# A change to a kernel

A Trainium2 kernel in raw Bass. Each change is traced through the code before it is run; then its result is given, and at the end why.

## The inputs

From the reference program:

~~~python
kernel_name = 'mk_seq_postln_d1_jaxref_r4_864b27'
_drawn_inputs = setup_inputs
def setup_inputs(seed: int=0):
    np.random.seed(seed)
    _w = jnp.asarray
    def _L0_attn_setup():
        import jax, jax.numpy as jnp
        import numpy as np
        B, L, DM = (4, 512, 256)
        key = jax.random.key(seed)
        ks = jax.random.split(key, 13)
        n = lambda k, shape, s=1.0: jax.random.normal(k, shape, dtype=jnp.float32) * s
        W_SCALE = 0.02
        K_SCALE = 0.02
        return {'u': n(ks[0], (B, L, DM)), 'Wq': n(ks[1], (DM, DM), W_SCALE), 'bq': n(ks[2], (DM,), W_SCALE), 'Wk': n(ks[3], (DM, DM), W_SCALE), 'bk': n(ks[4], (DM,), W_SCALE), 'Wv': n(ks[5], (DM, DM), W_SCALE), 'bv': n(ks[6], (DM,), W_SCALE), 'k_kernel': n(ks[7], (DM, L), K_SCALE), 'k_D': n(ks[8], (DM,)), 'ssm_kernel': n(ks[9], (DM, L), K_SCALE), 'D': n(ks[10], (DM,)), 'Wo': n(ks[11], (DM, DM), W_SCALE), 'bo': n(ks[12], (DM,), W_SCALE)}
    _L0_attn_in = _L0_attn_setup()
    def _L0_ffn_setup():
        import jax, jax.numpy as jnp
        import numpy as np
        import math
        BETA = 0.9
        THRESHOLD = 1.0
        NUM_STEPS = 5
        ALPHA = 2.0
        @jax.custom_vjp
        def spike_fn(u):
            return (u > 0).astype(u.dtype)
        def _spike_fwd(u):
            return (spike_fn(u), u)
        def _spike_bwd(u, g):
            s = jnp.pi / 2.0 * ALPHA * u
            return (g * (ALPHA / 2.0) / (1.0 + s * s),)
        spike_fn.defvjp(_spike_fwd, _spike_bwd)
        key = jax.random.key(seed)
        k1, k2, k3 = jax.random.split(key, 3)
        n_embd = 256
        x = jax.random.normal(k1, (4, 512, n_embd), dtype=jnp.float32)
        W_fc = jax.random.normal(k2, (4 * n_embd, n_embd), dtype=jnp.float32) / math.sqrt(n_embd)
        W_proj = jax.random.normal(k3, (n_embd, 4 * n_embd), dtype=jnp.float32) / math.sqrt(4 * n_embd)
        return {'x': x, 'W_fc': W_fc, 'W_proj': W_proj}
    _L0_ffn_in = _L0_ffn_setup()
    _d = {'L0_attn_u': _L0_attn_in['u'], 'L0_attn_Wq': _L0_attn_in['Wq'], 'L0_attn_bq': _L0_attn_in['bq'], 'L0_attn_Wk': _L0_attn_in['Wk'], 'L0_attn_bk': _L0_attn_in['bk'], 'L0_attn_Wv': _L0_attn_in['Wv'], 'L0_attn_bv': _L0_attn_in['bv'], 'L0_attn_k_kernel': _L0_attn_in['k_kernel'], 'L0_attn_k_D': _L0_attn_in['k_D'], 'L0_attn_ssm_kernel': _L0_attn_in['ssm_kernel'], 'L0_attn_D': _L0_attn_in['D'], 'L0_attn_Wo': _L0_attn_in['Wo'], 'L0_attn_bo': _L0_attn_in['bo'], 'L0_ffn_W_fc': _L0_ffn_in['W_fc'], 'L0_ffn_W_proj': _L0_ffn_in['W_proj']}
    _x0 = _d['L0_attn_u']
    _d['L0_attn_u'] = jax.random.normal(jax.random.fold_in(jax.random.key(seed), 1), (16, 512, 256), dtype=_x0.dtype)
    del _x0
    return _d
def setup_inputs(seed=0):
    import zlib
    import numpy as np
    out = dict(_drawn_inputs(seed))
    spreads = {}
    factors = {'L0_attn_bq': 8.0,
     'L0_attn_bk': 8.0,
     'L0_attn_bv': 8.0,
     'L0_attn_k_kernel': 5.25,
     'L0_attn_k_D': 2.704,
     'L0_attn_ssm_kernel': 5.227}
    for name, (base, spread) in spreads.items():
        noise = np.random.default_rng([zlib.crc32(name.encode()), seed]).standard_normal(out[name].shape)
        drawn = base * np.exp(spread * noise) if base else spread * noise
        out[name] = jnp.asarray(drawn.astype(out[name].dtype))
    for name, factor in factors.items():
        out[name] = (out[name] * factor).astype(out[name].dtype)
    return out
~~~

## The kernel

This version passes the check below. Parts that the changes do not touch are left out, as marked.

~~~python
from contextlib import ExitStack
import concourse.bass as bass
from concourse import mybir
ALU = mybir.AluOpType
ACT = mybir.ActivationFunctionType
F32 = mybir.dt.float32
F16 = mybir.dt.float16
BF16 = mybir.dt.bfloat16
I32 = mybir.dt.int32
AX = mybir.AxisListType
P = 128
B, L, D, F = 16, 512, 256, 1024
NI = L // P
DT = D // P
FT = F // P
TOK = B * L
COL = NI * B
CH = 32
NC = D // CH
G = 8
GPC = CH // G
NG = D // G
HG = G // 2
HP = P // 2
QP = P // 4
ROWS = P + D * 2 * L
NCOPY = 16
# ... lines 28 to 30 left out
NU = 8
UP = TOK // NU
BOTH = 4
PIECES = 2
# ... lines 35 to 60 left out
def build(nc, uT, u, wcat, wk_n, wv_n, bias, bo, k1, k2, kd1, kd2, woT, wfT, wpT, out):
    theta = spike_thresholds()
    STAIRS = 2 * len(theta)
    w16_dram = nc.dram_tensor("w16_dram", [P, NC, 2, DT * 3 * CH], F16, kind="Internal").ap()
    ksplit_dram = nc.dram_tensor("ksplit_dram", [2, D * 2 * L], F16, kind="Internal").ap()
    kpad_dram = nc.dram_tensor("kpad_dram", [2, NCOPY, ROWS], F16, kind="Internal").ap()
    with ExitStack() as ctx:
        def sb(name, shape, dt):
            return ctx.enter_context(nc.sbuf_tensor(name, shape, dt))
        def sem(name):
            return ctx.enter_context(nc.semaphore(name))
# ... lines 72 to 76 left out
        u_maxima = sb("u_maxima", [P, NU + 2], F32)
# ... lines 78 to 91 left out
        arena = sb("arena", [P, 628 * KB // 4], F32)
# ... lines 93 to 99 left out
        u16 = part(64, F16, "p (a t n) -> p a t n", a=2, t=DT)
# ... lines 101 to 106 left out
        causal = part(0.25, F16)
        zeros = part(0.25, F16)
        bias_b = part(3, F32, "p (c s d) -> p c s d", c=NC, s=3)
        T = part(6 * 8, F16, "p (k c a n) -> p k c a n", k=6, c=HG, a=2)
# ... lines 111 to 116 stand in the diff
        k_st = part(8, F32, "p (c t n) -> p c t n", c=2, t=DT)
        ksplit = part(8, F16, "p (c t a n) -> p c t a n", c=2, t=DT, a=2)
        w_st = part(6, F32, "p (c x) -> p c x", c=NC)
        wn_st = part(4, F32, "p (c t n) -> p c t n", c=2, t=DT)
# ... lines 121 to 157 left out
        ld_k, ld_w, ld_b, ld_wf, ld_wp, ld_wo = (sem(n) for n in ("ld_k", "ld_w", "ld_b", "ld_wf", "ld_wp", "ld_wo"))
        ld_u = [sem(f"ld_u{n}") for n in range(NU)]
        id_zero, id_done, part_max_done, all_max_done = (
            sem(n) for n in ("id_zero", "id_done", "part_max_done", "all_max_done"))
        u_maxima_done, u_max_done, scales1, scale_u, scales2 = (
            sem(n) for n in ("u_maxima_done", "u_max_done", "scales1", "scale_u", "scales2"))
        part_max2_done, all_max2_done, scales3 = (sem(n) for n in ("part_max2_done", "all_max2_done", "scales3"))
        vlink = sem("vlink")
        w_scaled, w_hi, w_lo, f_hi, f_lo = (sem(n) for n in ("w_scaled", "w_hi", "w_lo", "f_hi", "f_lo"))
        u_hi, u_lo, u_scaled, u_lo_pool = (sem(n) for n in ("u_hi", "u_lo", "u_scaled", "u_lo_pool"))
# ... lines 168 to 175 stand in the diff
            sem(n) for n in ("c1_copied_dve", "c1_half", "c2_half", "c2_widened"))
        ld_wcur = [sem(f"ld_wcur{r}") for r in range(2)]
        proj, proj_read, ktmp_ready, k_hi, k_lo = (sem(n) for n in ("proj", "proj_read", "ktmp_ready", "k_hi", "k_lo"))
        kv_ready, kv_hi, kv_lo, y_ready = (sem(n) for n in ("kv_ready", "kv_hi", "kv_lo", "y_ready"))
        ld_u_seq = [sem(f"ld_u_seq{n}") for n in range(2)]
        u_bo_ready, y_seq_ready, y_turned, yT_ready, wo_done = (
            sem(n) for n in ("u_bo_ready", "y_seq_ready", "y_turned", "yT_ready", "wo_done"))
        sum1_ready, moments1_ready, root1_ready, shift1_ready, x1_ready = (
            sem(n) for n in ("sum1_ready", "moments1_ready", "root1_ready", "shift1_ready", "x1_ready"))
        sum2_ready, moments2_ready, root2_ready, shift2_ready, out_ready = (
            sem(n) for n in ("sum2_ready", "moments2_ready", "root2_ready", "shift2_ready", "out_ready"))
        moments = [sem(f"moments{n}") for n in range(2)]
        var_eps_ready = [sem(f"var_eps_ready{n}") for n in range(2)]
        x_turned, x_hi, x_lo, up_done, relu_ready = (
            sem(n) for n in ("x_turned", "x_hi", "x_lo", "up_done", "relu_ready"))
        square_ready, h_hi, h_lo, down_done, stair, counts_turned = (
            sem(n) for n in ("square_ready", "h_hi", "h_lo", "down_done", "stair", "counts_turned"))
        stored = [sem(f"stored{n}") for n in range(2)]
# ... lines 194 to 197 left out
        POOL_PIECES = (5, 7)
        def quarter_of(a, quarter):
            return a.rearrange("p (m b) -> p m b", b=B)[:, :, 4 * quarter:4 * quarter + 4]
        def dense(a):
# ... lines 202 to 226 stand in the diff
                for s in range(PAIR):
                    step(s, pair * PAIR, True)
            last = (NC // 2 - 1) * PAIR
            for s in range(PAIR):
                step(s, last, s < GPC)
        @block.sync
        def _(sp):
            for c, k in enumerate((k1, k2)):
                sp.dma_start(k_st[:, c], k.rearrange("(t p) n -> p t n", p=P)).then_inc(ld_k, 16)
            sp.dma_start(w_st, wcat).then_inc(ld_w, 16)
            for c, w in enumerate((wk_n, wv_n)):
                sp.dma_start(wn_st[:, c], w.rearrange("(t p) n -> p t n", p=P)).then_inc(ld_w, 16)
            for n in range(NU):
                sp.dma_start(u_st[:, :, n * UP:(n + 1) * UP],
                             uT.rearrange("(t p) n -> p t n", p=P)[:, :, n * UP:(n + 1) * UP]).then_inc(ld_u[n], 16)
            def spread(g):
                at, n = g * SLICE, SLICE // 16
                for conv in range(2):
                    src = ksplit_dram[conv, at:at + SLICE].rearrange("(r n) -> r n", n=n)
                    dst = kpad_dram[conv, :, P + at:P + at + SLICE].rearrange("k (r n) -> r k n", n=n)
                    sp.dma_start(dst, src.unsqueeze(1).to_broadcast([16, NCOPY, n])).then_inc(kpad_out[g % NKP], 16)
            def load_windows(conv, half, g):
                row = HG * 2 * L
# ... lines 250 to 264 stand in the diff
                             ).then_inc(ld_wcur[r], 16)
            sp.wait_ge(w16_out, 16)
            load_w(0, 0)
            load_w(1, 1)
            sp.wait_ge(kpad_zero, 1)
            sp.dma_start(kpad_dram[:, :, 0:P].rearrange("c k n -> (c k) n"), zeros[0:2 * NCOPY, :]).then_inc(kpad_head, 16)
            sp.wait_ge(ksplit_out, 32)
            for g in range(3):
                spread(g)
            sp.wait_ge(kpad_head, 16)
            for conv, g in ((0, 0), (0, 1), (1, 0)):
                for half in range(2):
# ... lines 277 to 288 stand in the diff
                    sp.wait_ge(proj, GPC * (chunk - 1))
# ... lines 290 to 309 stand in the diff
                    sp.dma_start(wp_st, wpT.rearrange("(t p) n -> p t n", p=P)).then_inc(ld_wp, 16)
            sp.dma_start(wo, woT.rearrange("(t p) n -> p t n", p=P)).then_inc(ld_wo, 16)
            sp.dma_start(bo_b[:, 0:D], bo.partition_broadcast(P)).then_inc(ld_wo, 16)
            sp.wait_ge(c2_half, 2 * (NG - 1))
            def load_u(b, r):
                sp.dma_start(u_bo[:, r], u[bass.ds(b * NI, NI)].rearrange("i p n -> p i n")).then_inc(ld_u_seq[r], 16)
            def store(b, r):
                sp.wait_ge(out_ready, b + 1)
                sp.dma_start(out[bass.ds(b * NI, NI)].rearrange("i p n -> p i n"), out_buf[:, r]).then_inc(stored[r], 16)
            def next_u(b, r):
                sp.wait_ge(sum1_ready, b - 1)
# ... lines 321 to 324 left out
            with sp.Fori(0, B // 2 - 2) as pair:
# ... lines 326 to 334 left out
            for r in range(2):
                sp.wait_ge(stored[r], 16 * (B // 2))
        @block.scalar
        def _(act):
# ... lines 339 to 362 left out
            for n in range(NU):
                piece, hi = u_st[:, :, n * UP:(n + 1) * UP], u16[:, 0, :, n * UP:(n + 1) * UP]
                if n in POOL_PIECES:
                    nc.scalar.activation(piece, piece, ACT.Copy, scale=d_scale[:, 0:1]).then_inc(u_scaled, 1)
                    act.wait_ge(u_scaled, POOL_PIECES.index(n) + 1)
# ... lines 368 to 370 left out
            def k_part(quarter, r, n):
                act.wait_ge(ktmp_ready, n + 1)
                nc.scalar.activation(quarter_of(k16[:, r, 0], quarter), dense(ktmp[:, quarter % 2]), ACT.Copy
                                     ).then_inc(k_hi, 1)
            def copy_windows(s, g, half):
                act.wait_ge(c1_masked, 2 * g + half + 1)
                nc.scalar.activation(*shifted(windows1_of(s, half)), ACT.Copy).then_inc(c1_copied, 1)
# ... lines 378 to 390 stand in the diff
                k_part(quarter, 0, quarter)
                if quarter < 2:
                    copy_windows(0, 0, quarter)
            with act.Fori(0, NC // 2 - 1) as pair:
                for s in range(PAIR):
                    step(s, pair * PAIR, True)
            for s in range(PAIR):
                step(s, NG - PAIR, s < GPC)
# ... lines 399 to 411 left out
            def hidden_relu(i, f):
                act.wait_ge(up_done, i * FT + f + 1)
                if not isinstance(i, int) or i >= 1:
# ... lines 415 to 420 left out
            def body(i, r, left, turn=None):
                first = isinstance(i, int) and i == 0
                if not first:
# ... lines 424 to 431 left out
                if left:
                    if not first:
# ... lines 434 to 436 left out
                if not first:
# ... lines 438 to 440 left out
            act.wait_ge(y_ready, NG)
# ... lines 442 to 461 left out
        def _(pool):
            nc.gpsimd.memset(ident[:, :], 0.0).then_inc(id_zero, 1)
            nc.gpsimd.memset(zeros, 0.0).then_inc(kpad_zero, 1)
            nc.gpsimd.memset(causal, 1.0).then_inc(id_zero, 1)
# ... lines 466 to 468 left out
            nc.gpsimd.affine_select(out=ident[:, :], in_=ident[:, :], compare_op=ALU.not_equal, fill=1.0,
                                    base=0, pattern=[[-1, P]], channel_multiplier=1).then_inc(id_done, 1)
            nc.gpsimd.affine_select(out=causal, in_=causal, compare_op=ALU.is_ge, fill=0.0,
                                    base=0, pattern=[[1, P]], channel_multiplier=-1).then_inc(id_done, 1)
# ... lines 473 to 475 left out
            nc.gpsimd.partition_all_reduce(all_max[:, 0:NST], part_max[:, 0:NST], P, bass.bass_isa.ReduceOp.max
# ... lines 477 to 484 left out
            nc.gpsimd.partition_all_reduce(u_max[:, :], u_maxima[:, NU:NU + 1], P, bass.bass_isa.ReduceOp.max
                                           ).then_inc(u_max_done, 1)
            def k_part(quarter, r, n):
                pool.wait_ge(k_hi, n + 1)
# ... lines 489 to 499 stand in the diff
                nc.gpsimd.tensor_tensor(u16[:, 1, :, cols], u_st[:, :, cols], u16[:, 0, :, cols], ALU.subtract
                                        ).then_inc(u_lo_pool, 1)
            for n in POOL_PIECES:
                split_u(n)
            for quarter in range(GPC):
                k_part(quarter, 0, quarter)
            phase1(pool, step)
            pool.wait_ge(part_max2_done, 1)
            nc.gpsimd.partition_all_reduce(all_max[:, cF:cF + 3], part_max[:, cF:cF + 3], P, bass.bass_isa.ReduceOp.max
                                           ).then_inc(all_max2_done, 1)
            def gather(i, r):
                if not isinstance(i, int) or i >= 2:
                    pool.wait_ge(y_turned, i - 1)
                nc.gpsimd.tensor_copy(y_seq[:, r], y_by_token[:, :, :, bass.ds(i, 1)].rearrange("p i d b -> p i (d b)")
                                      ).then_inc(y_seq_ready, 1)
            def add_bo(i, r, nth):
                pool.wait_ge(ld_u_seq[r], 16 * nth)
                nc.gpsimd.tensor_tensor(u_bo[:, r], u_bo[:, r],
                                        bo_b[:, 0:D].unsqueeze(1).to_broadcast([P, NI, D]), ALU.add
# ... lines 519 to 531 left out
            pool.wait_ge(y_ready, NG)
# ... lines 533 to 537 left out
            def body(i, r, nth, left, first=False):
# ... lines 539 to 542 left out
                if not first:
                    root(1, i - 1)
                if left > 1:
                    add_bo(i + 2, r, nth)
# ... lines 547 to 557 left out
        def _(pe):
            def project(quarter, r, n, banks=PA, before=0):
                if not isinstance(n, int) or n > before:
                    pe.wait_ge(proj_read, n - before)
                for b in range(4 * quarter, 4 * quarter + 4):
                    for i in range(NI):
                        o = banks[:, i, b % 4 * P:b % 4 * P + 3 * CH]
                        tok = b * L + i * P
                        k = 0
                        for t in range(DT):
                            for x, w in ((0, 0), (0, 1), (1, 0)):
                                last = nc.tensor.matmul(o, u16[:, x, t, tok:tok + P],
# ... lines 570 to 572 left out
                last.then_inc(proj, 1)
            def convolve(conv, out, data, windows_of, nth, done):
                for half in range(2):
                    if conv == 0 and isinstance(nth, int) and nth > NG - GPC:
                        pe.wait_ge(*((c1_copied_dve, nth - (NG - GPC)) if half else (c1_copied, nth + NG - GPC)))
                    else:
                        pe.wait_ge((c1_copied, c2_copied)[conv], 2 * nth + half - 1)
                    for c in range(HG):
                        ch = half * HG + c
                        k = 0
# ... lines 583 to 589 stand in the diff
                                                        start=(k == 0), stop=(k == 3 * NI - 1))
                                k += 1
                    last.then_inc(done, 1)
            pe.wait_ge(ld_wcur[0], 16)
            for quarter in range(GPC):
                pieces = (quarter + 1) * NU // GPC
                by_pool = sum(n < pieces for n in POOL_PIECES)
                pe.wait_ge(u_lo, pieces - by_pool)
                if by_pool:
                    pe.wait_ge(u_lo_pool, by_pool)
                project(quarter, 0, quarter, PAS[quarter % 2], 1)
            def conv1(s, g, k_ready):
                pe.wait_ge(k_lo, k_ready)
                if not isinstance(g, int) or g >= 2:
# ... lines 604 to 616 stand in the diff
                    if s % GPC == 0:
                        pe.wait_ge(ld_wcur[(s // GPC + 1) % 2], (pair + s // GPC + 1) * 16)
                    project(s % GPC, (s // GPC + 1) % 2, g + GPC, PA, int(first))
                if first:
                    pe.wait_ge(proj_read, GPC)
                conv1(s, g, base + (s // GPC + 1) * GPC)
                if not first:
                    conv2((s - 1) % PAIR, g - 1)
            for s in range(PAIR):
                step(s, 0, True, 0, s == 0)
            for pair in range(1, NC // 2):
                for s in range(PAIR):
                    step(s, pair * PAIR, pair < NC // 2 - 1 or s < GPC, pair)
            conv2(PAIR - 1, NG - 1)
# ... lines 631 to 636 left out
            def turn_y(i, r):
                pe.wait_ge(y_seq_ready, i + 1)
                if not isinstance(i, int) or i >= 2:
# ... lines 640 to 642 left out
            def project_out(i):
                pe.wait_ge(yT_ready, i + 1)
                if not isinstance(i, int) or i >= 1:
                    pe.wait_ge(sum1_ready, i)
                if not isinstance(i, int) or i >= 3:
# ... lines 648 to 658 left out
            def up(i, r, parts):
                pe.wait_ge(x_hi, i + 1)
                pe.wait_ge(x_lo, i + 1)
                for f in parts:
                    if not (isinstance(i, int) and i == 0 and f < 2):
# ... lines 664 to 671 left out
            def down_part(t, f, h, w, first, last):
                return nc.tensor.matmul(PD[:, t], wp16[:, w, f, t * P:(t + 1) * P], h16[:, h, f], start=first, stop=last)
            def down_first(i):
                if not isinstance(i, int) or i >= 1:
# ... lines 676 to 731 left out
        def _(dve):
# ... lines 733 to 737 left out
            def pow2(dst, inv, src, tmp):
                link(nc.vector.tensor_scalar(tmp, src, 1e-12, None, ALU.max))
                link(nc.vector.tensor_scalar(tmp.bitcast(I32), tmp.bitcast(I32), 0x7F800000, None, ALU.bitwise_and))
                link(nc.vector.tensor_scalar(dst.bitcast(I32), tmp.bitcast(I32), -1.0, float(268 << 23),
                                             ALU.mult, ALU.add))
                link(nc.vector.tensor_scalar(inv.bitcast(I32), dst.bitcast(I32), -1.0, float(254 << 23),
                                             ALU.mult, ALU.add))
            nc.vector.memset(T[HP:P].rearrange("p k c a n -> p (k c a) n")[:, :, 0:HP], 0.0).then_inc(t_zero, 1)
            nc.vector.memset(T[QP:HP, 4:6].rearrange("p k c a n -> p (k c a) n")[:, :, 0:QP], 0.0).then_inc(t_zero, 1)
# ... lines 747 to 771 left out
            for n in range(NU):
                dve.wait_ge(ld_u[n], 16)
                max_abs(u_maxima[:, n:n + 1], u_st[:, :, n * UP:(n + 1) * UP])
            nc.vector.tensor_reduce(u_maxima[:, NU:NU + 1], u_maxima[:, 0:NU], AX.X, ALU.max).then_inc(u_maxima_done, 1)
# ... lines 776 to 778 left out
            link(nc.vector.tensor_scalar(scratch[:, 0:1], u_max[:, :], all_max[:, cLV:cLV + 1], all_max[:, cBV:cBV + 1],
                                         ALU.mult, ALU.add))
            link(nc.vector.tensor_scalar(data_max[:, 1:2], u_max[:, :], all_max[:, cLK:cLK + 1], all_max[:, cBK:cBK + 1],
                                         ALU.mult, ALU.add))
            link(nc.vector.tensor_scalar(data_max[:, 2:3], data_max[:, 1:2], all_max[:, cL1:cL1 + 1], scratch[:, 0:1],
                                         ALU.mult, ALU.mult))
            pow2(d_scale[:, 1:3], d_unscale[:, 1:3], data_max[:, 1:3], scratch[:, 1:3])
            uw = read_factor[:, 1:2]
            link(nc.vector.tensor_tensor(uw, d_unscale[:, 0:1], w_unscale[:, cW:cW + 1], ALU.mult))
            nc.vector.tensor_tensor(read_factor[:, 0:1], uw, d_scale[:, 1:2], ALU.mult)
            link(nc.vector.tensor_scalar(scratch[:, 0:1], d_scale[:, 2:3], d_unscale[:, 1:2], w_unscale[:, cK1:cK1 + 1], ALU.mult, ALU.mult))
            link(nc.vector.tensor_tensor(read_factor[:, 2:3], scratch[:, 0:1], uw, ALU.mult))
            nc.vector.tensor_scalar(read_factor[:, 3:4], d_unscale[:, 2:3], w_unscale[:, cK2:cK2 + 1], uw, ALU.mult, ALU.mult)
            nc.vector.tensor_scalar(bias_b[:, :, 1:3], bias_b[:, :, 1:3], d_scale[:, 0:1], w_scale[:, cW:cW + 1],
                                    ALU.mult, ALU.mult)
            nc.vector.tensor_scalar(bias_b[:, :, 0], bias_b[:, :, 0], d_scale[:, 1:2], None, ALU.mult
                                    ).then_inc(scales2, 1)
            dve.wait_ge(scales2, 1)
            def split_u(n):
                dve.wait_ge(u_hi, n + 1)
                cols = slice(n * UP, (n + 1) * UP)
                nc.vector.scalar_tensor_tensor(u16[:, 1, :, cols], u_st[:, :, cols], d_scale[:, 0:1], u16[:, 0, :, cols],
                                               ALU.mult, ALU.subtract).then_inc(u_lo, 1)
            def read_projection(quarter, r, n, chunk, banks=PA):
                dve.wait_ge(proj, n + 1)
                if not isinstance(n, int) or n >= 2:
                    dve.wait_ge(k_lo, n - 1)
                tiles = banks.rearrange("p i (b x) -> p x (i b)", b=4)
# ... lines 807 to 813 stand in the diff
                        nc.vector.scalar_tensor_tensor(dst.rearrange("p (d i) b -> p d (i b)", i=NI), src, read_factor[:, 0:1], bb,
                                                       ALU.mult, ALU.add).then_inc(ktmp_ready, 1)
                    else:
                        last = nc.vector.tensor_tensor(dst.rearrange("p (d i) b -> p d i b", i=NI),
                                                       src.rearrange("p d (i b) -> p d i b", b=4),
                                                       bb.rearrange("p d (i b) -> p d i b", b=4), ALU.add)
                last.then_inc(proj_read, 1)
            def mask(conv, s, g, half):
# ... lines 822 to 834 stand in the diff
                if isinstance(g, int) and g >= NG - GPC:
# ... lines 836 to 849 stand in the diff
                for n in range(quarter * NU // GPC, (quarter + 1) * NU // GPC):
                    if n not in POOL_PIECES:
                        split_u(n)
                if quarter == 0:
                    dve.wait_ge(u_lo, 2)
                if quarter == 1:
                    windows1(0, 0)
# ... lines 857 to 862 stand in the diff
            nc.vector.memset(T3[QP:HP].rearrange("p k c a n -> p (k c a) n")[:, :, 0:QP], 0.0).then_inc(t3_zero, 1)
            def times_v(s, g, n):
                dve.wait_ge(c1_half, 2 * g + 2)
                dve.wait_ge(proj_read, n)
                v = vbuf[:, s // GPC, group_of(s):group_of(s) + GC]
                nc.vector.scalar_tensor_tensor(v, PC1[:, s % 2], read_factor[:, 2:3], v, ALU.mult, ALU.mult
                                               ).then_inc(kv_ready, 1)
            def times_q(s, g):
                dve.wait_ge(c2_half, 2 * g + 2)
                q = qy[:, bass.ds(g * GC, GC)]
                nc.vector.scalar_tensor_tensor(q, PC2[:, s % 2], read_factor[:, 3:4], q, ALU.mult, ALU.mult
# ... lines 874 to 892 stand in the diff
                for s in range(PAIR):
                    step(s, pair * PAIR, True, pair * 2)
            for s in range(PAIR):
                step(s, NG - PAIR, s < GPC, NC - 2)
                if s == GPC - 1:
                    nc.vector.memset(T2[HP:P].rearrange("p k c a n -> p (k c a) n")[:, :, 0:HP], 0.0
                                     ).then_inc(t_zero, 1)
                    nc.vector.memset(T2[QP:HP].rearrange("p k c a n -> p (k c a) n")[:, :, 0:QP], 0.0
                                     ).then_inc(t_zero, 1)
                    dve.wait_ge(t_zero, 4)
# ... lines 903 to 914 stand in the diff
            b32 = relu_scale[:, :].bitcast(I32)
            link(nc.vector.tensor_scalar(b32, w_scale[:, cH:cH + 1].bitcast(I32), 1, None, ALU.logical_shift_right))
            link(nc.vector.tensor_scalar(b32, b32, float(127 << 22), None, ALU.add))
            link(nc.vector.tensor_scalar(b32, b32, 0x7F800000, None, ALU.bitwise_and))
            link(nc.vector.tensor_scalar(read_factor[:, 4:5], relu_scale[:, :], w_unscale[:, cF:cF + 1], 1.0 / X1S, ALU.mult, ALU.mult))
            link(nc.vector.tensor_scalar(scratch[:, 0:1], relu_scale[:, :], relu_scale[:, :], w_scale[:, cP:cP + 1], ALU.mult, ALU.mult))
            for n, edge in enumerate(theta):
                last = nc.vector.tensor_scalar(stair_at[:, n:n + 1], scratch[:, 0:1], edge, None, ALU.mult)
            last.then_inc(scales3, 1)
            dve.wait_ge(f_hi, 1)
            nc.vector.scalar_tensor_tensor(wf16[:, 1], wf_st, w_scale[:, cF:cF + 1], wf16[:, 0],
                                           ALU.mult, ALU.subtract).then_inc(f_lo, 1)
            dve.wait_ge(f_hi, 2)
            nc.vector.scalar_tensor_tensor(wp16[:, 1], wp_st, w_scale[:, cP:cP + 1], wp16[:, 0],
                                           ALU.mult, ALU.subtract).then_inc(f_lo, 1)
# ... lines 930 to 939 left out
            def norm_shift(half, i):
                dve.wait_ge((root1_ready, root2_ready)[half], i + 1)
                nc.vector.scalar_tensor_tensor(neg_mean[:, half], mean_var[:, half, :, 0], -1.0, inv_root[:, half], ALU.mult, ALU.mult
                                               ).then_inc((shift1_ready, shift2_ready)[half], 1)
            def first_sum(i, r):
                dve.wait_ge(wo_done, i + 1)
                dve.wait_ge(u_bo_ready, i + 1)
                if not isinstance(i, int) or i >= 1:
# ... lines 948 to 951 left out
            def split_x(i, r):
                dve.wait_ge(x_hi, i + 1)
                nc.vector.scalar_tensor_tensor(x16[:, r, 1], PT, X1S, x16[:, r, 0], ALU.mult, ALU.subtract
                                               ).then_inc(x_lo, 1)
            def square(i, f):
                dve.wait_ge(relu_ready, i * FT + f + 1)
                if not (isinstance(i, int) and i == 0 and f < 4):
                    dve.wait_ge(h_lo, i * FT + f - 3)
                nc.vector.tensor_tensor(h_square[:, f % 4], relu_h[:, f], relu_h[:, f], ALU.mult).then_inc(square_ready, 1)
# ... lines 961 to 970 left out
            def second_sum(i, r, first):
                dve.wait_ge(counts_turned, i + 1)
                if not first:
                    dve.wait_ge(out_ready, i)
                nc.vector.scalar_tensor_tensor(x2.rearrange("p i n -> p (i n)"), PN.rearrange("p i n -> p (i n)"), 1.0 / len(theta),
                                               x1[:, r].rearrange("p i n -> p (i n)"), ALU.mult, ALU.add
# ... lines 977 to 1029 left out
~~~

## The check

Each version is built for the chip and then run in the instruction-level simulator with its race detector on. The run must end, and the outputs must be finite and agree with the reference within bounds. A version can fail by a data race, a semaphore race, a deadlock, NaN or inf, wrong values, a read of memory that it has not written, or a refusal by the build. The simulator fills memory that was never written with NaN and refuses most reads of bytes that still belong to an earlier tile.

## Change 1, to the kernel above

~~~diff
--- before.py
+++ after.py
@@ -111,6 +111,7 @@
         at[0] = 48 * KB
         T2 = part(2 * 8, F16, "p (k c a n) -> p k c a n", k=2, c=HG, a=2)
         T3 = qy[:, (NC - 2) * CH * COL:].bitcast(F16).rearrange("p (k c a n) -> p k c a n", k=2, c=HG, a=2)
+        T4 = u16[:, :, :, 0:TOK // GPC].rearrange("p k t (c n) -> p k t c n", n=L)
         at[0] = 0
         w16 = part(6, F16, "p (c a x) -> p c a x", c=NC, a=2)
         at[0] = kv_at
@@ -168,8 +169,9 @@
         kpad_zero, kpad_hi, kpad_lo, kpad_head, ksplit_out, w16_out = (
             sem(n) for n in ("kpad_zero", "kpad_hi", "kpad_lo", "kpad_head", "ksplit_out", "w16_out"))
         kpad_out = [sem(f"kpad_out{n}") for n in range(NKP)]
-        t_in = [sem(f"t_in{n}") for n in range(10)]
-        t3_zero = sem("t3_zero")
+        t_in = [sem(f"t_in{n}") for n in range(4)]
+        t2_in = [sem(f"t2_in{n}") for n in range(8)]
+        t3_zero, t4_zero = (sem(n) for n in ("t3_zero", "t4_zero"))
         t_zero, c1_masked, c2_masked, c1_copied, c2_copied = (
             sem(n) for n in ("t_zero", "c1_masked", "c2_masked", "c1_copied", "c2_copied"))
         c1_copied_dve, c1_half, c2_half, c2_widened = (
@@ -202,25 +204,35 @@
             return a.rearrange("p (m b) -> p m b", b=4)
         def group_of(s):
             return (s % GPC) * GC
-        IN_T, IN_T2, IN_T3 = range(3)
-        def place_of(g):
-            if g % 2 and g < NG - 3 * GPC:
-                return IN_T3
-            return IN_T2 if g % 2 == 0 and g >= NG - GPC else IN_T
-        def prepared_ahead(g):
-            return g <= NG - 3 * GPC or g >= NG - GPC
-        def users_of(place, g):
-            return [n for n in range(g) if place_of(n) == place]
+        BASE, LATE, QUERY, TOKENS = range(4)
+        QUERY_UNTIL = NG - 3 * GPC
+        TOKENS_FROM = NG - 2 * GPC
+        def slot_of(g, half):
+            if g >= TOKENS_FROM:
+                return ((LATE if g >= NG - GPC else TOKENS, half) if g % 2 == 0 else (BASE, half))
+            if g < QUERY_UNTIL:
+                return (QUERY, half) if g % 2 else (BASE, half)
+            three = ((BASE, 0), (BASE, 1), (QUERY, 1))
+            return three[(2 * (g - QUERY_UNTIL) + half) % 3]
+        SLOTS = [(place, half) for place in range(4) for half in range(2)]
+        USES = {slot: [(g, h) for g in range(NG) for h in range(2) if slot_of(g, h) == slot] for slot in SLOTS}
+        def use_before(g, half):
+            uses = USES[slot_of(g, half)]
+            n = uses.index((g, half))
+            return uses[n - 1] if n else None
         def windows1_of(s, half):
             return T[:, s % 2 * 2 + half]
         def windows2_of(g, half):
-            return (T[:, 4 + half], T2[:, half], T3[:, half])[place_of(g)]
+            place, nth = slot_of(g, half)
+            if place == TOKENS:
+                return T4[:, nth].rearrange("p t (c a) n -> p t (c a) n", a=2)
+            t = (T[:, 4 + nth], T2[:, nth], T3[:, nth])[place]
+            return t.rearrange("p (t c) a n -> p t (c a) n", t=2)
         def shifted(windows):
             t = windows.rearrange("p c a n -> p (c a) n")
             return t[HP:P, :, HP:L], t[0:HP, :, 0:L - HP]
-        def shifted_quarter(windows):
-            t = windows.rearrange("p c a n -> p (c a) n")
-            return t[QP:HP, :, QP:L], t[0:QP, :, 0:L - QP]
+        def widened(windows, n):
+            return windows[n:2 * n, :, :, n:L], windows[0:n, :, :, 0:L - n]
         PAIR = 2 * GPC
         def phase1(eng, step):
             with eng.Fori(0, NC // 2 - 1) as pair:
@@ -250,15 +262,24 @@
                 first = kpad_dram[conv, 0, P + (2 * g + half) * row:]
                 if conv == 0 and half == 0:
                     sp.wait_ge(kpad_out[g % NKP], 32 * (g // NKP + 1))
-                slot = 4 + 2 * place_of(g) + half if conv else g % 2 * 2 + half
-                windows = windows2_of(g, half) if conv else windows1_of(g, half)
-                parts, pieces = (QP, 1) if conv else (HP, PIECES)
-                run, c = row // pieces, HG // pieces
-                for n in range(pieces):
-                    sp.dma_start(windows[0:parts, n * c:(n + 1) * c].rearrange("p c a n -> p (c a n)"),
-                                 bass.AP(first.tensor, first.offset + n * run,
-                                         [[ROWS - parts // NCOPY, NCOPY], [-1, parts // NCOPY], [1, run]])
-                                 ).then_inc(t_in[slot], 16)
+                run, c = row // PIECES, HG // PIECES
+                if conv:
+                    place, nth = slot_of(g, half)
+                    for n in range(PIECES if place == TOKENS else 1):
+                        windows, size = windows2_of(g, half)[0:QP], run
+                        if place == TOKENS:
+                            windows = windows[:, n].rearrange("p c n -> p (c n)")
+                        else:
+                            windows, size = windows.rearrange("p t c n -> p (t c n)"), row
+                        sp.dma_start(windows, bass.AP(first.tensor, first.offset + n * run,
+                                                      [[ROWS - QP // NCOPY, NCOPY], [-1, QP // NCOPY], [1, size]])
+                                     ).then_inc(t2_in[2 * place + nth], 16)
+                else:
+                    for n in range(PIECES):
+                        sp.dma_start(windows1_of(g, half)[0:HP, n * c:(n + 1) * c].rearrange("p c a n -> p (c a n)"),
+                                     bass.AP(first.tensor, first.offset + n * run,
+                                             [[ROWS - HP // NCOPY, NCOPY], [-1, HP // NCOPY], [1, run]])
+                                     ).then_inc(t_in[g % 2 * 2 + half], 16)
             def load_w(chunk, r):
                 sp.dma_start(wcur[:, r].rearrange("p a t x -> p (a t x)"),
                              w16_dram[:, bass.ds(chunk, 1)].rearrange("p c a x -> p (c a x)")
@@ -277,12 +298,23 @@
                     load_windows(conv, half, g)
             for g in range(3, AHEAD):
                 spread(g)
-            def load_windows2(g):
-                earlier = users_of(place_of(g), g)
-                for half in range(2):
-                    if earlier:
-                        sp.wait_ge(c2_half, 2 * earlier[-1] + half + 1)
-                    load_windows(1, half, g)
+            def load_windows2(g, half):
+                if use_before(g, half):
+                    g0, h0 = use_before(g, half)
+                    sp.wait_ge(c2_half, 2 * g0 + h0 + 1)
+                elif slot_of(g, half)[0] == QUERY:
+                    sp.wait_ge(u_lo, NU - len(POOL_PIECES))
+                    sp.wait_ge(u_lo_pool, len(POOL_PIECES))
+                elif slot_of(g, half)[0] == TOKENS:
+                    sp.wait_ge(proj, GPC * (NC - 1) + 1)
+                elif slot_of(g, half)[0] == LATE:
+                    sp.wait_ge(proj, GPC * NC)
+                    sp.wait_ge(c2_half, 2 * (NG - GPC - 2) + 2)
+                load_windows(1, half, g)
+            def loaded_at(g, half):
+                if use_before(g, half):
+                    return max(g - 1, use_before(g, half)[0] + 1)
+                return 0 if slot_of(g, half)[0] == QUERY else TOKENS_FROM if slot_of(g, half)[0] == TOKENS else g - 1
             for s in range(NG):
                 chunk = s // GPC + 2
                 if s % GPC == 0 and chunk < NC:
@@ -290,20 +322,17 @@
                     load_w(chunk, chunk % 2)
                 if s + AHEAD < NG:
                     spread(s + AHEAD)
-                if s == 0:
-                    sp.wait_ge(u_lo, NU - len(POOL_PIECES))
-                    sp.wait_ge(u_lo_pool, len(POOL_PIECES))
-                    load_windows2(1)
+                second = [(g, half) for g in range(1, NG) for half in range(2) if loaded_at(g, half) == s]
+                for g, half in second:
+                    if not use_before(g, half) and slot_of(g, half)[0] != LATE:
+                        load_windows2(g, half)
                 if s + 2 < NG:
                     for half in range(2):
                         sp.wait_ge(c1_half, 2 * s + half + 1)
                         load_windows(0, half, s + 2)
-                if not prepared_ahead(s):
-                    load_windows2(s)
-                if s and s + 1 < NG and prepared_ahead(s + 1):
-                    if s == NG - GPC - 1:
-                        sp.wait_ge(proj, GPC * NC)
-                    load_windows2(s + 1)
+                for g, half in second:
+                    if use_before(g, half) or slot_of(g, half)[0] == LATE:
+                        load_windows2(g, half)
                 if s == NG - 3:
                     sp.dma_start(wf_st, wfT.rearrange("(t p) n -> p t n", p=P)).then_inc(ld_wf, 16)
                 if s == NG - 2:
@@ -378,13 +407,13 @@
             def step(s, base, more):
                 if not (isinstance(base, int) and base + s == NG - 1):
                     copy_windows(s + 1, base + s + 1, 0)
-                    if not (isinstance(base, int) and base + s + 1 >= NG - GPC):
-                        copy_windows(s + 1, base + s + 1, 1)
-                if more:
-                    k_part(s % GPC, (s // GPC + 1) % 2, base + s + GPC)
                 act.wait_ge(kv_ready, base + s + 1)
                 nc.scalar.activation(kv16[:, s % 2, 0], vbuf[:, s // GPC, group_of(s):group_of(s) + GC], ACT.Copy
                                      ).then_inc(kv_hi, 1)
+                if more:
+                    k_part(s % GPC, (s // GPC + 1) % 2, base + s + GPC)
+                if not (isinstance(base, int) and base + s + 1 >= NG - GPC):
+                    copy_windows(s + 1, base + s + 1, 1)
             act.wait_ge(ksplit_out, 32)
             act.wait_ge(w_lo, 1)
             for quarter in range(GPC):
@@ -489,11 +518,11 @@
                 nc.gpsimd.tensor_tensor(quarter_of(k16[:, r, 1], quarter), dense(ktmp[:, quarter % 2]),
                                         quarter_of(k16[:, r, 0], quarter), ALU.subtract).then_inc(k_lo, 1)
             def step(s, base, more):
-                if more:
-                    k_part(s % GPC, (s // GPC + 1) % 2, base + s + GPC)
                 pool.wait_ge(kv_hi, base + s + 1)
                 nc.gpsimd.tensor_tensor(kv16[:, s % 2, 1], vbuf[:, s // GPC, group_of(s):group_of(s) + GC],
                                         kv16[:, s % 2, 0], ALU.subtract).then_inc(kv_lo, 1)
+                if more:
+                    k_part(s % GPC, (s // GPC + 1) % 2, base + s + GPC)
             def split_u(n):
                 pool.wait_ge(u_hi, n + 1)
                 cols = slice(n * UP, (n + 1) * UP)
@@ -583,7 +612,7 @@
                         for delta in range(NI):
                             cols = (NI - delta) * B
                             for tp, xp in ((0, 0), (0, 1), (1, 0)):
-                                win = windows_of(half)[:, c, tp]
+                                win = windows_of(half, c, tp)
                                 last = nc.tensor.matmul(out[:, ch * COL + delta * B:(ch + 1) * COL],
                                                         win[:, delta * P:(delta + 1) * P],
                                                         data(xp, ch)[:, 0:cols],
@@ -604,13 +633,14 @@
                     pe.wait_ge(kv_ready, g - 1)
                 convolve(0, PC1[:, s % 2], lambda a, ch: k16[:, s // GPC, a,
                                                              group_of(s) + ch * COL:group_of(s) + (ch + 1) * COL],
-                         lambda half: windows1_of(s, half), g + 1, c1_half)
+                         lambda half, c, a: windows1_of(s, half)[:, c, a], g + 1, c1_half)
             def conv2(s, g):
                 pe.wait_ge(kv_lo, g + 1)
                 if not isinstance(g, int) or g >= 2:
                     pe.wait_ge(y_ready, g - 1)
                 convolve(1, PC2[:, s % 2], lambda a, ch: kv16[:, s % 2, a, ch * COL:(ch + 1) * COL],
-                         lambda half: windows2_of(g, half), g + 1, c2_half)
+                         lambda half, c, a: windows2_of(g, half)[:, c // 2, c % 2 * 2 + a],
+                         g + 1, c2_half)
             def step(s, base, more, pair, first=False):
                 g = base + s
                 if more:
@@ -807,7 +837,8 @@
                 for s, dst in ((0, dense(ktmp[:, quarter % 2])), (1, quarter_of(vbuf[:, r], quarter)),
                                (2, quarter_of(qy[:, bass.ds(chunk * CH * COL, CH * COL)], quarter))):
                     if s == 2 and quarter == 0 and chunk >= NC - 2:
-                        dve.wait_ge(c2_half, 2 * users_of(IN_T3, NG)[-1] + chunk - (NC - 2) + 1)
+                        g0, h0 = USES[QUERY, chunk - (NC - 2)][-1]
+                        dve.wait_ge(c2_half, 2 * g0 + h0 + 1)
                     bb = bias_b[:, bass.ds(chunk, 1), s].rearrange("p c d -> p (c d)").to_broadcast([P, CH, NI * 4])
                     src = tiles[:, s * CH:(s + 1) * CH]
                     if s == 0:
@@ -822,13 +853,16 @@
                 if conv == 0:
                     dve.wait_ge(t_in[s % 2 * 2 + half], 8 * PIECES * (g - s % 2) + 16 * PIECES)
                 else:
-                    place = place_of(g)
-                    dve.wait_ge(t_in[4 + 2 * place + half], 16 * (len(users_of(place, g)) + 1))
-                n = QP if conv else HP
-                windows = windows2_of(g, half) if conv else windows1_of(s, half)
-                tri = windows[0:n].rearrange("p c a n -> p (c a) n")[:, :, 0:n]
-                nc.vector.tensor_tensor(tri, tri, causal[0:n, 0:n].unsqueeze(1).to_broadcast([n, 2 * HG, n]),
-                                        ALU.mult).then_inc((c1_masked, c2_masked)[conv], 1)
+                    place, nth = slot_of(g, half)
+                    times = USES[place, nth].index((g, half)) + 1
+                    dve.wait_ge(t2_in[2 * place + nth], 16 * times * (PIECES if place == TOKENS else 1))
+                if conv:
+                    tri, all_taps = windows2_of(g, half)[0:QP, :, :, 0:QP], causal[0:QP, 0:QP]
+                    all_taps = all_taps.unsqueeze(1).unsqueeze(1).to_broadcast([QP, 2, HG, QP])
+                else:
+                    tri = windows1_of(s, half)[0:HP].rearrange("p c a n -> p (c a) n")[:, :, 0:HP]
+                    all_taps = causal[0:HP, 0:HP].unsqueeze(1).to_broadcast([HP, 2 * HG, HP])
+                nc.vector.tensor_tensor(tri, tri, all_taps, ALU.mult).then_inc((c1_masked, c2_masked)[conv], 1)
             def windows1(s, g):
                 for half in range(2):
                     mask(0, s, g, half)
@@ -836,14 +870,30 @@
                     dve.wait_ge(c1_masked, 2 * g + 2)
                     nc.vector.tensor_copy(*shifted(windows1_of(s, 1))).then_inc(c1_copied_dve, 1)
             def windows2(g):
-                for half in range(2):
-                    mask(1, g, g, half)
-                for half in range(2):
+                if g == 1:
+                    dve.wait_ge(t3_zero, 2)
+                if g == TOKENS_FROM:
+                    nc.vector.memset(T4[HP:P].rearrange("p k t x n -> p (k t) x n")[:, :, :, 0:HP], 0.0).then_inc(t4_zero, 1)
+                    nc.vector.memset(T4[QP:HP].rearrange("p k t x n -> p (k t) x n")[:, :, :, 0:QP], 0.0).then_inc(t4_zero, 1)
+                    dve.wait_ge(t4_zero, 2)
+                def widen(half):
                     dve.wait_ge(c2_masked, 2 * g + half + 1)
-                    nc.vector.tensor_copy(*shifted_quarter(windows2_of(g, half))).then_inc(c2_widened, 1)
-                for half in range(2):
+                    nc.vector.tensor_copy(*widened(windows2_of(g, half), QP)).then_inc(c2_widened, 1)
+                def copy(half):
                     dve.wait_ge(c2_widened, 2 * g + half + 1)
-                    nc.vector.tensor_copy(*shifted(windows2_of(g, half))).then_inc(c2_copied, 1)
+                    nc.vector.tensor_copy(*widened(windows2_of(g, half), HP)).then_inc(c2_copied, 1)
+                if QUERY_UNTIL < g < TOKENS_FROM:
+                    for half in range(2):
+                        mask(1, g, g, half)
+                        widen(half)
+                        copy(half)
+                else:
+                    for half in range(2):
+                        mask(1, g, g, half)
+                    for half in range(2):
+                        widen(half)
+                    for half in range(2):
+                        copy(half)
             dve.wait_ge(id_done, 2)
             dve.wait_ge(t_zero, 2)
             for quarter in range(GPC):
@@ -857,6 +907,7 @@
                 if quarter:
                     read_projection(quarter - 1, 0, quarter - 1, 0, PAS[(quarter - 1) % 2])
             read_projection(GPC - 1, 0, GPC - 1, 0, PAS[(GPC - 1) % 2])
+            windows1(1, 1)
             dve.wait_ge(u_lo, NU - len(POOL_PIECES))
             dve.wait_ge(u_lo_pool, len(POOL_PIECES))
             nc.vector.memset(T3[HP:P].rearrange("p k c a n -> p (k c a) n")[:, :, 0:HP], 0.0).then_inc(t3_zero, 1)
@@ -874,19 +925,16 @@
                                                ).then_inc(y_ready, 1)
             def step(s, base, more, chunk, first=False):
                 g = base + s
-                if not (first and s < 2):
-                    times_q((s - 2) % PAIR, g - 2)
-                if not (isinstance(base, int) and g == NG - 1):
-                    windows1((s + 1) % PAIR, g + 1)
-                if g:
-                    if g == 2:
-                        dve.wait_ge(t3_zero, 2)
-                    windows2(g - 1)
+                times_v(s, g, base + (s // GPC + 1) * GPC)
                 if more:
                     if s % GPC == 0 and not (first and s == 0):
                         dve.wait_ge(kv_lo, g)
                     read_projection(s % GPC, (s // GPC + 1) % 2, g + GPC, chunk + s // GPC + 1)
-                times_v(s, g, base + (s // GPC + 1) * GPC)
+                if g:
+                    times_q((s - 1) % PAIR, g - 1)
+                windows2(g)
+                if g + 2 < NG:
+                    windows1((s + 2) % PAIR, g + 2)
             for s in range(PAIR):
                 step(s, 0, True, 0, True)
             for pair in range(1, NC // 2 - 1):
@@ -903,12 +951,10 @@
                 if s == PAIR - 2:
                     dve.wait_ge(ld_wf, 16)
                     max_abs(part_max[:, cF:cF + 1], wf_st)
-            windows2(NG - 1)
             dve.wait_ge(ld_wp, 16)
             max_abs(part_max[:, cP:cP + 1], wp_st)
             nc.vector.tensor_scalar(part_max[:, cH:cH + 1], part_max[:, cF:cF + 1], part_max[:, cF:cF + 1], D * D * 1.001,
                                     ALU.mult, ALU.mult).then_inc(part_max2_done, 1)
-            times_q(PAIR - 2, NG - 2)
             times_q(PAIR - 1, NG - 1)
             dve.wait_ge(all_max2_done, 1)
             pow2(w_scale[:, 3:6], w_unscale[:, 3:6], all_max[:, 3:6], scratch[:, 0:3])
~~~

### Trace

1. The hunks, in order.
   - Adds `T4`, a view of `u16` tokens 0:2048.
   - `t_in` shrinks to 4; adds `t2_in` (8) and `t4_zero`.
   - `place_of` becomes `slot_of`, `USES`, `use_before`. `windows2_of` becomes [p, 2, 4, 512].
   - `load_windows` uses `t2_in` for conv 1, with two pieces in `T4`.
   - SP loads conv 2 windows by half, at `loaded_at`.
   - ACT and Pool do the `kv16` split before `k_part`. ACT's second half copy comes last.
   - PE picks windows by (half, c, a).
   - DVE: new query wait, `mask`, `windows2` and early `windows1(1, 1)`. `step` runs times_v, read, times_q(g-1), windows2(g), windows1(g+2). The tail drops two calls.

2. Constants: NG=32, NC=8, GPC=4, HG=4, COL=64, QUERY_UNTIL=20, TOKENS_FROM=24.
   - Below 20, even g uses BASE and odd g uses QUERY.
   - For 20 to 23 the order is (20,0) B0, (20,1) B1, (21,0) Q1, (21,1) B0, (22,0) B1, (22,1) Q1, (23,0) B0, (23,1) B1.
   - From 24, odd g is BASE, 24 and 26 TOKENS, 28 and 30 LATE.

3. Is `T4` laid out as a window? `u16` is [P,2,2,8192]. The slice gives [P,2,2,4,512], so one half is [P,2,4,512], or 8 windows. Channel c, part a is linear index 2c+a, which `[:, c // 2, c % 2 * 2 + a]` selects. Piece n of `run` = 2048 elements fills `windows[:, n]`, contiguous and in the same order. `T`, `T2` and `T3` regroup to the same shape. The memset's `(k t)` merges strides 16384 and 8192 and leaves three free dimensions; mask and copies also have three. Both mask inputs start at partition 0, so the Trainium skill's VectorE warning about inputs in different quadrants does not apply.

4. Are the tokens dead when `T4` is filled? Quarter 0 reads batches 0..3, exactly tokens 0:2048. Its last projection is n=28, raising `proj` to 29. SP waits `GPC * (NC - 1) + 1` = 29. DVE waits `proj` 29 in `read_projection` n=28 before the memset in `windows2(24)`. Later quarters read tokens from 2048. The memset touches partitions 32..127 and the DMA 0..31. Closed by `dve.wait_ge(t4_zero, 2)` for the zeros and by `t2_in` for the data.

5. Are all parts of `T4` written? Rows 0:32 come from DMA and are masked in columns 0:32. Rows 32:64 are zero in columns 0:32, then widened. Rows 64:128 are zero in columns 0:64, then copied. For g=26 the zeros remain, because DMA and copies miss them.

6. Does `T2` collide with `T4`? `T2` begins at 48 KB of the arena. The base of `u16` is left out. If it is 0, `T2` half 0 covers `T4[:, 1]` at t=1 (48..52 KB). The last `T4` use is g=26, finished at `c2_half` 54. The LATE load waits `proj` 32 and 2*26+2 = 54. DVE clears `T2` after step 27, where `times_q(26)` waited 54 and the n=31 read waited `proj` 32. The later `wf_st` DMA at s=29 follows the SP wait. Even full overlap is ordered.

7. Does the query write hit `T3` in use? `T3[:,0]` is chunk 6's 8 KB and `T3[:,1]` chunk 7's. Chunk 6 is read from g=20 after USES[QUERY,0][-1]=(19,0), `c2_half` 39. PE signals that in step 20 after conv1(20), needing nothing later from DVE. Chunk 7 is read at g=24 after (22,1), `c2_half` 46, signalled in PE step 23. First use: DVE zeroes `T3` after the `u_lo` waits, SP makes the same waits, and `windows2(1)` waits `t3_zero`.

8. Can the SP order deadlock? First trips: s=0 loads (1,0),(1,1), then c1 of 2. s=1 loads (2,h) after `c2_half` 1 and 2, from conv2(0) in PE step 1. Middle:
   - s=20: (21,0) waits 40.
   - s=21: (21,1) waits 41, (22,0) waits 42.
   - s=22: (22,1) waits 43, (23,0) waits 44.
   - s=23: (23,1) waits 45.
   
   At s=22, 43 comes from conv2(21), whose windows DVE finished in step 21. They needed only 41 from conv2(20). At s=24 the TOKENS load waits `proj` 29, raised at the start of PE step 24; then (25,h) waits 47 and 48. LATE at s=27 waits 54 from PE step 27. At s=30, (31,h) waits 59 and 60, from conv2(29) in PE step 30. No wait points forward.

9. Does the DVE order cycle? Step g needs `c1_half` 2g+2. conv1(g) uses windows masked in step g-2, hence the early `windows1(1, 1)`. The copies come from ACT step g-1, after `k_part(g+3)`, fed by DVE step g-1 before its later waits. At g=4, `proj_read` 8 was reached in step 3 and `k_lo` 8 comes from Pool step 3. `times_q(g-1)` needs conv2(g-1) in PE step g, with windows from DVE step g-1 and `kv_lo` g from Pool step g-1. `windows1(g+2)` needs loads SP issues after `c1_half` of g. All exist.

10. Are the reused buffers still guarded?
   - `kv16[:, g % 2]` is rewritten after `kv_ready` g+1; DVE has already passed `times_q(g-2)` in step g-1, so conv2(g-2) is done.
   - The `vbuf` overwrite at g=4 waits `kv_lo` 4.
   - `k16` half 0 is overwritten after `ktmp_ready` 9, which follows `proj` 9, after conv1(3) on PE; the Trainium skill states that MATMULs complete in program order.
   - `PC1` and `PC2` keep `kv_ready` g-1 and `y_ready` g-1, and the latter is met by `times_q(g-2)` in step g-1.

11. Could a semaphore be met by the wrong increments? The Trainium skill warns that two DMAs in flight sharing a semaphore can fill each other's count. Each `t2_in` belongs to one slot; TOKENS waits the full 32 per use. A reload of a slot waits for the PE's use, which follows DVE's wait. (21,1) is B0's 12th use, waiting 192, matching ten even groups plus (20,0). `t_in` 0..3 keeps its formula, with parity (g+2)%2.

12. Is conv 1 data present in `kpad_dram` for each conv 2 load? That load itself has no `kpad_out` wait. c1 of g is issued at s=g-2 and waits 32 counts, covering both `conv` DMAs. `loaded_at` is at least g-1 (for g=1 the c1 load is initial), so the wait precedes it.

13. Counts at the end: ACT makes 56 + 4 copies; for g=28, PE waits `c1_copied` 57 and `c1_copied_dve` 1. DVE step 31 runs `windows2(31)`; the tail's `times_q(PAIR - 1, NG - 1)` brings `y_ready` to 32. The removed tail calls now run inside steps 31 and 31 (`times_q(30)`, `windows2(31)`). Groups 21..23 mask, widen and copy by half, with `c2_masked` values 2g+half+1 still rising.

14. Weighing: no step leaves a fault. The riskiest access is `T4` over live `u16` and then under `T2`; `sp.wait_ge(proj, GPC * (NC - 1) + 1)`, DVE's own `proj` wait and `c2_half` 54 close it. The unseen arena offsets are the remaining doubt. The forecast is a pass.

Verdict before the run: it passes the check (chance of passing: 86 in 100).

### Result

The version passed the check. It also gave the right result on a Trainium2 chip.

## Why change 1 passed

A near version failed with a data race:

~~~text
RaceCondition: Single-core race (core 0)
WRITE(arena) without proper synchronization with prior op READ(arena) which is PE instruction #8330, but this WRITE is only synchronized with PE instructions through #8256.
Prior Instruction I-10306 :  PE Matmult out=[dt.float32@ps_set+3456:[[4096, 128], [1, 64]]] in=[dt.float16@arena_set+50816:[[80384, 128], [1, 64]], dt.float16@arena_set+24576:[[80384, 128], [1, 128]]] start_tensor_calc=False stop_tensor_calc=False tile_size=(128, 128) tile_position=(0, 0) 
Current Instruction I-13177 : DVE Memset out=[dt.uint32@arena_set+2584576:[[40192, 64], [256, 16], [1, 32]]] mode=Const constant=0  update:S[t_zero]++1
~~~

From that version to this one (the hunks that bear on the fault; 3 others are left out):

~~~diff
--- before.py
+++ after.py
@@ -925,14 +926,14 @@
             def step(s, base, more, chunk, first=False):
                 g = base + s
-                if not (first and s < 2):
-                    times_q((s - 2) % PAIR, g - 2)
-                if not (isinstance(base, int) and g == NG - 1):
-                    windows1((s + 1) % PAIR, g + 1)
+                times_v(s, g, base + (s // GPC + 1) * GPC)
                 if more:
                     if s % GPC == 0 and not (first and s == 0):
                         dve.wait_ge(kv_lo, g)
                     read_projection(s % GPC, (s // GPC + 1) % 2, g + GPC, chunk + s // GPC + 1)
-                times_v(s, g, base + (s // GPC + 1) * GPC)
+                if g:
+                    times_q((s - 1) % PAIR, g - 1)
                 windows2(g)
+                if g + 2 < NG:
+                    windows1((s + 2) % PAIR, g + 2)
             for s in range(PAIR):
                 step(s, 0, True, 0, True)
@@ -955,5 +956,4 @@
             nc.vector.tensor_scalar(part_max[:, cH:cH + 1], part_max[:, cF:cF + 1], part_max[:, cF:cF + 1], D * D * 1.001,
                                     ALU.mult, ALU.mult).then_inc(part_max2_done, 1)
-            times_q(PAIR - 2, NG - 2)
             times_q(PAIR - 1, NG - 1)
             dve.wait_ge(all_max2_done, 1)
~~~

The easiest place to break is 48 KB into the arena, where `T2` lies over `T4[:, 1]` at t=1.

The near message fits this. Its uint32 offset is 64 × 40192 + 12288, so partition 64, byte 49152: the `T2[HP:P]` memset after step 27. The matmul reads fp16 element 24576, the same byte, with 64 moving columns. That fits half 1, c=2, a=0 of conv 2 in `T4`, and group 26 is the last such use. Instruction #8330 is 74 after #8256. In a 96-matmul convolution, the 74th is the last delta-0 read of that window. So #8256 is very likely the end of conv1(27).

In the near version step 27 ran `times_q((s - 2) % PAIR, g - 2)`, covering conv2(25), and its last PE wait was `times_v(27)` on `c1_half` 56. conv2(26) follows conv1(27) on PE, so nothing held the memset back. Now step 27 runs `times_q((s - 1) % PAIR, g - 1)`, whose `dve.wait_ge(c2_half, 2 * g + 2)` is 54, the end of conv2(26), before the memset.

The deciding rule, from the code and the message: a write by one engine over aliased bytes that another engine reads needs a wait or a barrier that covers that engine's last read of them, and here `c1_half` 56 does not cover conv2(26), which follows conv1(27) on PE. The SP reload has its own wait for 54.

The trace in hindsight. The forecast was right. Step 6 decided it: it took the overlap as possible and closed the memset with `times_q(26)` waiting 54. It rested on a base left out of the print. The near message supports base 0 for `u16`, since 24576 is 16384 + 8192, so the overlap is real and the doubt of step 14 about that offset is settled.

One false step, 9: "The copies come from ACT step g-1, after `k_part(g+3)`". Only the half 1 copy follows `k_part`; the half 0 copy opens the step. The order argument survives. The other counts, among them 39, 46, 192, 57 and 60, recount correctly.

To carry over. When a change reorders pipeline steps around a buffer that aliases another, check that the waits the writing engine has passed before its first overwrite cover the last reader in the other buffer, not merely an earlier instruction on that reader's engine.
